# A change to a kernel

A Trainium2 kernel in raw Bass. Each change is traced through the code before it is run; then its result is given, and at the end why.

## The inputs

From the reference program:

~~~python
kernel_name = 'mk_cond_seq_d2_seqx_r8_b1f871'
~~~

The reference program's inputs, by name, type and shape:

~~~text
x: float32 [2, 512, 128]
cond_1024: float32 [2, 128]
L0_cond_norm1_w: float32 [128]
L0_cond_film1_w: float32 [128, 256]
L0_cond_film1_b: float32 [256]
L0_cond_q_w: float32 [128, 128]
L0_cond_q_b: float32 [128]
L0_cond_k_w: float32 [128, 128]
L0_cond_k_b: float32 [128]
L0_cond_v_w: float32 [128, 128]
L0_cond_v_b: float32 [128]
L0_cond_proj_w: float32 [128, 128]
L0_cond_proj_b: float32 [128]
L0_cond_norm2_w: float32 [128]
L0_cond_film2_w: float32 [128, 256]
L0_cond_film2_b: float32 [256]
L0_cond_mlp_w1: float32 [128, 512]
L0_cond_mlp_b1: float32 [512]
L0_cond_mlp_w2: float32 [512, 128]
L0_cond_mlp_b2: float32 [128]
L1_cond_W_ada: float32 [128, 128]
L1_cond_b_ada: float32 [128]
L1_cond_ln1_g: float32 [128]
L1_cond_ln1_b: float32 [128]
L1_cond_Wqkv: float32 [3072, 128]
L1_cond_qn_g: float32 [64]
L1_cond_qn_b: float32 [64]
L1_cond_kn_g: float32 [64]
L1_cond_kn_b: float32 [64]
L1_cond_Wout: float32 [128, 1024]
L1_cond_mlp_g: float32 [128]
L1_cond_mlp_b: float32 [128]
L1_cond_Wgate: float32 [8, 128]
L1_cond_fc1s: float32 [8, 512, 128]
L1_cond_b1s: float32 [8, 512]
L1_cond_fc2s: float32 [8, 128, 512]
L1_cond_b2s: float32 [8, 128]
~~~

## The kernel

This version passes the check below. Parts that the changes do not touch are left out, as marked.

~~~python
from contextlib import ExitStack
import concourse.bass as bass
from concourse import mybir
P = 128
F32 = mybir.dt.float32
F32R = mybir.dt.float32r
BF16 = mybir.dt.bfloat16
I32 = mybir.dt.int32
ALU = mybir.AluOpType
ACT = mybir.ActivationFunctionType
AX = mybir.AxisListType.X
BYTES = {F32: 4, F32R: 4, BF16: 2, I32: 4}
# ... lines 13 to 19 left out
def wait(eng, semaphore, value):
    if isinstance(value, int) and value <= 0:
        return
    eng.wait_ge(semaphore, value)
def spread(ap, shape):
    return ap.unsqueeze(len(shape) - 1).to_broadcast(shape)
def film_attention_then_expert_choice(
# ... lines 27 to 30 left out
    B, N, D = x.shape
    TOK = B * N
    TC = TOK // P
    NC = N // P
    HD = qn_g.shape[0]
    H = Wqkv.shape[0] // 3 // HD
    WC = Wqkv.shape[0] // P
    KC = H * HD // P
    HID = mlp_w1.shape[1]
    HC = HID // P
    E, DD, _ = fc1s.shape
    CAP = TOK // E
    DC = DD // P
    UNITS = H * B
    PER = 4
# ... lines 46 to 54 left out
    with ctx:
        class Area:
            def __init__(self, start):
                self.at = start
            def __call__(self, name, shape, dt=F32):
                size = BYTES[dt]
                for n in shape[1:]:
                    size *= n
                t = nc.alloc_sbuf_tensor_at(name, shape, dt, offset=self.at)
                self.at += (size + 31) // 32 * 32
                return t
        def sem(name):
            return ctx.enter_context(nc.semaphore(name))
        bank = [ctx.enter_context(nc.psum_tensor(f"bank{i}", [P, 512], F32)) for i in range(6)]
        pair = ctx.enter_context(nc.psum_tensor("pair", [P, 2, 512], F32))
        bank += [pair[:, 0, :], pair[:, 1, :]]
        keep = Area((nc.sbuf_base + 31) // 32 * 32)
        ident = keep("ident", [P, P])
        ones_bf = keep("ones_bf", [P, P], BF16)
        before_bf = keep("before_bf", [P, P], BF16)
        iota_row = keep("iota_row", [P, P])
        minus_half = keep("minus_half", [P, TC])
        early_rows = keep("early_rows", [EARLY, P])
        late_rows = keep("late_rows", [NROWS - EARLY, P])
# ... lines 79 to 85 stand in the diff
        table_call = keep("table_call", [P, 2])
        centre = keep("centre", [P, TC])
# ... lines 88 to 95 stand in the diff
        h_T = early("h_T", [P, TOK])
        h_hi = early("h_hi", [P, TOK], F32R)
        h_lo = early("h_lo", [P, TOK], F32R)
        fc_start = early.at
        sq0 = early("sq0", [P, TC, D])
        xn = early("xn", [P, TC, D])
        mlp_start = early.at
        qT0 = early("qT0", [P, TOK])
        kT0 = early("kT0", [P, TOK])
        v0 = early("v0", [P, TC, D])
        oT0 = early("oT0", [P, TOK])
        u0 = Area(mlp_start)("u0", [P, HC, TOK])
        x_mid = early("x_mid", [P, TC, D])
        p0 = early("p0", [P, 2, N])
        pT0 = early("pT0", [P, 2, NC, P])
        soft0 = early("soft0", [P, TC, 3])
        film1 = early("film1", [P, 2 * D])
        film2 = early("film2", [P, 2 * D])
        wq0 = early("wq0", [P, D])
        wk0 = early("wk0", [P, D])
        wv0 = early("wv0", [P, D])
        wp0 = early("wp0", [P, D])
        w10 = early("w10", [P, HID])
        w20 = early("w20", [P, HC, D])
        wada = early("wada", [P, D])
        wada_T = early("wada_T", [P, D])
        wgate = early("wgate", [E, D])
# ... lines 123 to 129 stand in the diff
        fc2_raw = experts("fc2_raw", [P, E, DD])
        fc1_T = experts("fc1_T", [P, E, DD])
        fc2_T = experts("fc2_T", [P, E, DC, D])
# ... lines 133 to 148 stand in the diff
        lows = loop("lows", [P, 2, 2, N], F32R)
# ... lines 150 to 161 stand in the diff
        xa_T = moe2("xa_T", [P, TOK])
        tn_sq = moe2("tn_sq", [P, TC, D])
        y_hi = Area(area_start)("y_hi", [P, E, D], F32R)
        y_lo = Area(area_start + 4 * E * D)("y_lo", [P, E, D], F32R)
        y_sum = Area(area_start + 8 * E * D)("y_sum", [P, 2, D])
        final = Area(area_start + 12 * E * D)("final", [P, TC, D])
        sum_T = Area(area_start + 16 * E * D)("sum_T", [P, TOK])
        xg = moe("xg", [P, E, CAP])
        ug = moe("ug", [P, 2, DC, CAP])
        gate = moe("gate", [P, TC, E])
        gate_x = moe("gate_x", [P, TC, E])
        gate_m = moe("gate_m", [P, 2, TC])
        gate_r = moe("gate_r", [P, TC, E, 2], F32R)
        at_least = moe("at_least", [P, TC, CANDS, E], BF16)
        above = moe("above", [P, TC, E], BF16)
# ... lines 177 to 189 left out
        early_in, late_in, film1_in, film2_in, wada_in, x_loaded, qkv_in, bcast_in, mlp_in, wqkv_in, wout_in, fc_in = (
            sem(n) for n in ("early_in", "late_in", "film1_in", "film2_in", "wada_in", "x_loaded", "qkv_in", "bcast_in", "mlp_in",
                             "wqkv_in", "wout_in", "fc_in"))
        proj_in = sem("proj_in")
        consts = sem("consts")
        act_step, dve_step, pool_step = sem("act_step"), sem("dve_step"), sem("pool_step")
        cols_T, cols_ready, cond_exp, silu_ready, film1_done, ada_done, affine_ready = (
            sem(n) for n in ("cols_T", "cols_ready", "cond_exp", "silu_ready", "film1_done",
                             "ada_done", "affine_ready"))
        norm_in, norm_sq, norm_ss, norm_rstd, norm_done, norm_T, h_act, h_dve, h_split = (
            sem(n) for n in ("norm_in", "norm_sq", "norm_ss", "norm_rstd", "norm_done", "norm_T",
                             "h_act", "h_dve", "h_split"))
        xpb_ready, xmb_ready = sem("xpb_ready"), sem("xmb_ready")
        qkv0_done, q0_ready, k0_ready, v0_ready = (
            sem(n) for n in ("qkv0_done", "q0_ready", "k0_ready", "v0_ready"))
        s0_done, max0_done, exp0_done, p0_ready, pT0_done, pT0_copied, o0_done, o0_copied, proj0_done, mid_ready = (
            sem(n) for n in ("s0_done", "max0_done", "exp0_done", "p0_ready", "pT0_done", "pT0_copied",
                             "o0_done", "o0_copied", "proj0_done", "mid_ready"))
# ... lines 208 to 214 stand in the diff
            sem(n) for n in ("kqT_done", "kq_affine", "highs_done", "lows_done", "q_hi_moved", "split_done",
                             "o_normed"))
        o_rec_done = sem("o_rec_done")
# ... lines 218 to 225 stand in the diff
        tn_means, tn_centred, tn_ss, tn_split = (
            sem(n) for n in ("tn_means", "tn_centred", "tn_ss", "tn_split"))
        digit_step, cmp_done, count_done = sem("digit_step"), sem("cmp_done"), sem("count_done")
        masks_ready, ranks_done, taken_ready, slots_done, slots_ready, hot_dve, hot_pool, gate_split = (
            sem(n) for n in ("masks_ready", "ranks_done", "taken_ready", "slots_done", "slots_ready",
                             "hot_dve", "hot_pool", "gate_split"))
        fcT_done, fcT_copied = sem("fcT_done"), sem("fcT_copied")
        xg_done, xg_ready, wslot_done, wslot_ready, hotT_done, hotT_copied = (
            sem(n) for n in ("xg_done", "xg_ready", "wslot_done", "wslot_ready", "hotT_done",
                             "hotT_copied"))
        sum_copied, sumT_done = sem("sum_copied"), sem("sumT_done")
        fc1_done, gelu_done, fc2_done, y_ready, sum_done, final_ready, stored = (
            sem(n) for n in ("fc1_done", "gelu_done", "fc2_done", "y_ready", "sum_done", "final_ready",
                             "stored"))
        def piece_at(t, p_in, lo=0, hi=P):
            half = p_in % 2 * (N // 2)
# ... lines 242 to 247 stand in the diff
        late_at = lambda name: ROWS[name][0] - EARLY
        early_loads = [(early_rows[ROWS[name][0]:ROWS[name][0] + ROWS[name][1], :], src) for name, src in (
            ("cond", cond), ("norm1_w", as_row(norm1_w)), ("film1_b", as_row(film1_b)), ("q_b", as_row(q_b)),
            ("k_b", as_row(k_b)))]
        late_loads = [(late_rows[late_at(name):late_at(name) + ROWS[name][1], :], src) for name, src in (
# ... lines 253 to 256 left out
        for name, halves in (("kq_g", (kn_g, qn_g)), ("kq_b", (kn_b, qn_b))):
            r = late_at(name)
            for half, v in enumerate(halves):
                late_loads.append((late_rows[r:r + 1, half * HD:half * HD + HD], v.rearrange("(a d) -> a d", a=1)))
        block = ctx.enter_context(nc.Block())
        @block.sync
        def _(sp):
            for dst, src in early_loads:
                sp.dma_start(dst, src).then_inc(early_in, 16)
            sp.dma_start(film1[:, :], film1_w).then_inc(film1_in, 16)
            for t, src in ((wq0, q_w), (wk0, k_w), (wv0, v_w)):
                sp.dma_start(t[:, :], src).then_inc(qkv_in, 16)
            for t, src in ((vb0, v_b), (pb0, proj_b), (mb0, mlp_b2)):
                sp.dma_start(t[:, :], src.rearrange("(a d) -> a d", a=1).to_broadcast([P, D]))\
                  .then_inc(bcast_in, 16)
            sp.dma_start(wada[:, :], W_ada).then_inc(wada_in, 16)
            for dst, src in late_loads:
                sp.dma_start(dst, src).then_inc(late_in, 16)
            sp.dma_start(film2[:, :], film2_w).then_inc(film2_in, 16)
# ... lines 276 to 282 stand in the diff
            sp.wait_ge(w_split, 1)
            sp.dma_start(fc1_raw[:, :, :, :], fc1s.rearrange("e (c p) d -> p e c d", p=P)).then_inc(fc_in, 16)
            sp.dma_start(fc2_raw[:, :, :], fc2s.rearrange("e d h -> d e h")).then_inc(fc_in, 16)
            sp.dma_start(b2_all[:, :, :], b2s.unsqueeze(0).to_broadcast([P, E, D])).then_inc(fc_in, 16)
            for half in range(2):
                sp.wait_ge(final_ready, half + 1)
                sp.dma_start(out[half].rearrange("(c p) d -> p c d", p=P),
                             final[:, half * NC:half * NC + NC, :]).then_inc(stored, 16)
            sp.wait_ge(stored, 32)
        @block.gpsimd
        def _(pool):
            steps = [0]
            def link(ins):
                steps[0] += 1
                ins.then_inc(pool_step, 1)
                pool.wait_ge(pool_step, steps[0])
            link(pool.memset(ident[:, :], 0.0))
            pool.affine_select(out=ident[:, :], in_=ident[:, :], compare_op=ALU.not_equal, fill=1.0, base=0,
                               pattern=[[-1, P]], channel_multiplier=1).then_inc(consts, 1)
            pool.memset(minus_half[:, :], -0.5).then_inc(consts, 1)
            link(pool.memset(ones_bf[:, :], 1.0))
            pool.affine_select(out=before_bf[:, :], in_=ones_bf[:, :], compare_op=ALU.is_gt, fill=0.0, base=0,
# ... lines 305 to 311 stand in the diff
                at = slice(b * NC, b * NC + NC)
                link(pool.tensor_scalar(meansq[:, at], sumsq[:, at], 1.0 / D, eps, ALU.mult, ALU.add))
                pool.tensor_tensor(rstd[:, at], meansq[:, at], minus_half[:, at], ALU.pow).then_inc(norm_rstd, 1)
# ... lines 315 to 319 left out
            bias = lambda t: t[:, :].unsqueeze(1).to_broadcast([P, TC, D])
            pool.tensor_tensor(x_in[:, :, :], x_in[:, :, :], bias(pb0), ALU.add).then_inc(xpb_ready, 1)
            norm_scale(1, 0, EPS0)
            norm_scale(1, 1, EPS0)
            pool.wait_ge(norm_done, 4)
# ... lines 325 to 336 stand in the diff
                wait(pool, ss_done, p + 1)
                wait(pool, normed, p)
                wait(pool, lows_done, p)
# ... lines 340 to 342 left out
            def piece_low(p, p_in):
                wait(pool, highs_done, p + 1)
                wait(pool, scores_done, group_unused(p, p_in))
                pool.tensor_tensor(piece_at(lows, p_in), kq32[:, :, :], piece_at(k_s, p_in).bitcast(F32),
                                   ALU.subtract).then_inc(lows_done, 1)
            def body(i, last=False):
                for j in range(PER):
                    u = i * PER + j
                    if not (last and j >= PER - 2):
# ... lines 352 to 363 left out
            for b in range(B):
                at = slice(b * NC, b * NC + NC)
                pool.wait_ge(tn_means, NC * (b + 1))
# ... lines 367 to 382 left out
        def _(act):
            act.dma_start(x_in[:, :, :], x.rearrange("b (c p) d -> p (b c) d", p=P)).then_inc(x_loaded, 16)
            act.dma_start(wqkv_raw[:, :, :], Wqkv.rearrange("(c p) d -> p c d", p=P)).then_inc(wqkv_in, 16)
# ... lines 386 to 392 left out
            act.activation(silu[:, 0, :], cols[:, 0:B], ACT.Exp, scale=-1.0).then_inc(cond_exp, 1)
            def into_h(k):
# ... lines 395 to 397 left out
                act.activation(h_T[:, 0:N], bank[1][:, :], ACT.Identity, bias=affine[:, k, 1, 0:1],
                               scale=affine[:, k, 0, 0:1]).then_inc(h_act, 1)
# ... lines 400 to 404 left out
            def turned0(g):
                act.wait_ge(pT0_done, g + 1)
                wait(act, o0_done, g - 1)
                act.activation(pT0[:, g % 2, :, :].rearrange("p c n -> p (c n)"), bank[3 + g % 2][:, :],
                               ACT.Copy).then_inc(pT0_copied, 1)
            for g in range(TC):
                act.wait_ge(max0_done, g + 1)
                wait(act, pT0_done, g - 1)
                act.activation(p0[:, g % 2, :], bank[1 + g % 2][:, :], ACT.Exp, bias=soft0[:, g, 0:1],
                               accum_out=soft0[:, g, 1:2]).then_inc(exp0_done, 1)
                if g >= 2:
                    turned0(g - 2)
            turned0(TC - 2)
            turned0(TC - 1)
# ... lines 419 to 437 stand in the diff
                b, c = n // HC, n % HC
                act.wait_ge(u0_done, n + 1)
                act.activation(u0[:, c, b * N:b * N + N], bank[3 + n % 2][:, :], ACT.Gelu,
                               bias=col("mlp_b1", c)).then_inc(gelu0_done, 1)
            act.wait_ge(consts, 2)
            act.activation(table_call[:, 0:1], minus_half[:, 0:1], ACT.Exp)
            act.wait_ge(norm_in, 1)
            square(xn, 0)
            into_h(2)
            act.wait_ge(norm_in, 2)
            square(xn, 1)
            qkv = pair[:, :, :].rearrange("p a (c w) -> p (a c) w", c=2)
            def piece_in(p, p_in):
                wait(act, qkv_done, p + 1)
                wait(act, sq_summed, p)
# ... lines 453 to 465 stand in the diff
                wait(act, kqT_done, p + 1)
# ... lines 467 to 477 stand in the diff
                act.activation(probs_T[:, c % 2, :, :].rearrange("p c n -> p (c n)"), bank[2 + c % 2][:, :],
                               ACT.Copy).then_inc(probs_copied, 1)
            def body(i, first=False, last=False):
                for j in range(PER):
                    u = i * PER + j
                    for c in range(NC):
                        g = u * NC + c
                        if c == 0 and not (last and j >= PER - 2):
                            piece_affine(u + 2)
                        if c == 1 and not (last and j >= PER - 3):
# ... lines 488 to 494 stand in the diff
            piece_affine(0)
            piece_in(1, 1)
            piece_place(0, 0)
# ... lines 498 to 500 left out
            body(0, first=True)
            with act.Fori(1, STEPS - 1) as i:
                body(i)
# ... lines 504 to 524 stand in the diff
            act.wait_ge(tn_means, TC)
            for t in range(TC):
                act.wait_ge(tn_centred, t // NC + 1)
                act.activation(tn_sq[:, t, :], tn[:, t, :], ACT.Square, accum_out=sumsq[:, t:t + 1])\
                   .then_inc(tn_ss, 1)
            for n in range(2 * E):
                act.wait_ge(fcT_done, n + 1)
                dst = fc1_T[:, n, :] if n < E else fc2_T[:, n - E, :, :].rearrange("p c d -> p (c d)")
                act.activation(dst, bank[1 + n % 4][:, :], ACT.Copy).then_inc(fcT_copied, 1)
            for c in range(TC):
                if c == TC - 1:
                    for q in range(2):
                        act.wait_ge(xg_done, q + 1)
                        act.activation(xg[:, 4 * q:4 * q + 4, :].rearrange("p e n -> p (e n)"),
                                       bank[1 + q][:, :], ACT.Identity, bias=col("mlp_b"),
                                       scale=col("mlp_g")).then_inc(xg_ready, 1)
# ... lines 541 to 553 left out
            act.activation(sum_T[:, 0:N], bank[7], ACT.Copy).then_inc(sum_copied, 1)
        @block.vector
        def _(dve):
            steps = [0]
            def link(ins):
                steps[0] += 1
                ins.then_inc(dve_step, 1)
                dve.wait_ge(dve_step, steps[0])
            def sum_squares(k, b):
                dve.wait_ge(norm_sq, 2 * k + b + 1)
                at = slice(b * NC, b * NC + NC)
                dve.tensor_reduce(sumsq[:, at], sq0[:, at, :], AX, ALU.add).then_inc(norm_ss, 1)
            def scaled(k, b, src):
                dve.wait_ge(norm_rstd, 2 * k + b + 1)
                at = slice(b * NC, b * NC + NC)
                dve.tensor_tensor(xn[:, at, :], src[:, at, :], spread(rstd[:, at], [P, NC, D]), ALU.mult)\
                   .then_inc(norm_done, 1)
            def into_h(k):
                dve.wait_ge(norm_T, 2 * k + 2)
                dve.tensor_scalar(h_T[:, N:TOK], bank[2][:, :], affine[:, k, 0, 1:2], affine[:, k, 1, 1:2],
                                  ALU.mult, ALU.add).then_inc(h_dve, 1)
# ... lines 575 to 581 left out
            dve.tensor_tensor(silu[:, 2, :], silu[:, 1, :], cols[:, 0:B], ALU.mult).then_inc(silu_ready, 1)
# ... lines 583 to 607 left out
            for b in range(B):
                dve.wait_ge(qkv0_done, 3 * b + 1)
                dve.tensor_scalar(qT0[:, b * N:b * N + N], bank[3 + b][:, :], col("q_b"), float(D) ** -0.5,
                                  ALU.add, ALU.mult).then_inc(q0_ready, 1)
                dve.wait_ge(qkv0_done, 3 * b + 3)
                dve.tensor_tensor(v0[:, b * NC:b * NC + NC, :],
                                  bank[(7, 0)[b]][:, :].rearrange("p (c d) -> p c d", d=D),
                                  vb0[:, :].unsqueeze(1).to_broadcast([P, NC, D]), ALU.add).then_inc(v0_ready, 1)
# ... lines 616 to 624 left out
            for g in range(TC + 1):
# ... lines 626 to 629 left out
                if g:
# ... lines 631 to 633 left out
                    dve.tensor_scalar(p0[:, k % 2, :], p0[:, k % 2, :], soft0[:, k, 2:3], None, ALU.mult)\
# ... lines 635 to 644 left out
            sum_squares(1, 0)
            batch_out0(1)
            scaled(1, 0, x_mid)
# ... lines 648 to 668 stand in the diff
                dve.wait_ge((h_act, h_dve)[b], 3)
                link(dve.tensor_copy(h_hi[:, at], h_T[:, at]))
                dve.tensor_tensor(h_lo[:, at], h_T[:, at], h_hi[:, at].bitcast(F32), ALU.subtract)\
# ... lines 672 to 674 left out
            scaled(2, 0, xn)
# ... lines 676 to 678 left out
            qkv = pair[:, :, :].rearrange("p a (c w) -> p (a c) w", c=2)
            def piece_ss(p):
                wait(dve, sq_done, p + 1)
                dve.tensor_reduce(qk_ss[:, :, :], qk_sq[:, :, :, :], AX, ALU.add).then_inc(sq_summed, 1)
# ... lines 683 to 686 left out
            def piece_norm(p, p_in):
# ... lines 688 to 690 left out
                dve.tensor_tensor(qk_n[:, p_in % 2, :, :, :],
                                  qkv[:, :, 0:2 * HD].rearrange("p c (t d) -> p c t d", d=HD),
                                  spread(qk_rstd[:, :, :], [P, NC, 2, HD]), ALU.mult).then_inc(normed, 1)
            def piece_high(p, p_in):
                wait(dve, kq_affine, p + 1)
                wait(dve, scores_done, group_unused(p, p_in))
                dve.tensor_copy(piece_at(k_s, p_in), kq32[:, :, :]).then_inc(highs_done, 1)
                wait(dve, highs_done, p + 1)
                dve.tensor_copy(piece_at(q_s, p_in, 0, HD), piece_at(k_s, p_in, HD, P).bitcast(F32))\
                   .then_inc(q_hi_moved, 1)
            def piece_low(p, p_in):
                wait(dve, lows_done, p + 1)
                dve.tensor_copy(piece_at(q_s, p_in, HD, P), piece_at(lows, p_in, HD, P).bitcast(F32))
                wait(dve, q_hi_moved, p + 1)
                dve.tensor_copy(piece_at(k_s, p_in, HD, P), piece_at(k_s, p_in, 0, HD).bitcast(F32))\
                   .then_inc(split_done, 1)
            def chunk_max(g, s):
# ... lines 708 to 727 stand in the diff
                        if c == 1 and not (last and j >= PER - 3):
                            piece_ss(u + 3)
                        if c == 2 and not (last and j >= PER - 2):
                            piece_low(u + 2, j + 2)
                        if c == 3 and not (last and j >= PER - 3):
                            piece_norm(u + 3, j + 3)
            piece_ss(0)
            scaled(2, 1, xn)
# ... lines 736 to 744 left out
            piece_low(1, 1)
            piece_norm(2, 2)
            body(0, first=True)
# ... lines 748 to 764 stand in the diff
                dve.memset(cand[:, c, :], start).then_inc(digit_step, 1)
            dve.memset(thr[:, :], 0).then_inc(digit_step, 1)
            dve.wait_ge(xaT_done, 2)
            dve.tensor_copy(xa_T[:, N:TOK], bank[6]).then_inc(xaT_dve, 1)
            logits = bank[7][:, 0:TC * E].rearrange("p (c e) -> p c e", e=E)
            dve.wait_ge(logits_done, 1)
            link(dve.tensor_reduce(gate_m[:, 0, :], logits, AX, ALU.max))
            dve.tensor_tensor(gate_x[:, :, :], logits, spread(gate_m[:, 0, :], [P, TC, E]), ALU.subtract)\
               .then_inc(logits_sub, 1)
            dve.wait_ge(gate_exp, 1)
            link(dve.tensor_reduce(gate_m[:, 0, :], gate_x[:, :, :], AX, ALU.add))
            link(dve.reciprocal(gate_m[:, 1, :], gate_m[:, 0, :]))
            link(dve.tensor_tensor(gate[:, :, :], gate_x[:, :, :], spread(gate_m[:, 1, :], [P, TC, E]), ALU.mult))
# ... lines 778 to 780 left out
            def settle(n, slot):
                done = INITS + OPS * n
                dve.wait_ge(digit_step, done - 1)
                for half in range(2):
                    at = slice(half * NC, half * NC + NC)
# ... lines 786 to 789 left out
                dve.tensor_scalar(next_offset[:, :, :], offset[:, slot, :, :], 1.0 / (1 << DIGIT), None,
                                  ALU.mult).then_inc(digit_step, 1)
                dve.tensor_scalar(offset[:, 1 - slot, :, :], offset[:, slot, :, :], 1.0 / (1 << DIGIT), None,
                                  ALU.mult).then_inc(digit_step, 1)
# ... lines 794 to 798 left out
                dve.scalar_tensor_tensor(out=hit[:, :, :], in0=counts, scalar=CAP - 0.5,
                                         in1=offset[:, slot, 0:1, :].to_broadcast([P, CANDS, E]),
                                         op0=ALU.is_ge, op1=ALU.mult).then_inc(digit_step, 1)
# ... lines 802 to 826 left out
            dve.tensor_tensor(taken[:, :, :], rank[:, :, :], above[:, :, :], ALU.add).then_inc(taken_ready, 1)
# ... lines 828 to 834 left out
            dve.tensor_scalar(slot_of[:, :, :], slot_of[:, :, :], NOWHERE, None, ALU.add).then_inc(slots_ready, 1)
# ... lines 836 to 854 left out
            dve.tensor_copy(sum_T[:, N:TOK], bank[5][:, :]).then_inc(sum_copied, 1)
            for half in range(2):
                dve.wait_ge(sumT_done, half + 1)
# ... lines 858 to 861 left out
        def _(pe):
            def turn4(dst, srcs):
                for n, s in enumerate(srcs):
                    last = pe.transpose(dst[:, n * P:n * P + P], s, ident[:, :])
                return last
            pe.wait_ge(consts, 1)
# ... lines 868 to 891 left out
            def turn_norm(k, b):
                pe.wait_ge(norm_done, 2 * k + b + 1)
                turn4(bank[1 + b], [xn[:, b * NC + c, :] for c in range(NC)]).then_inc(norm_T, 1)
# ... lines 895 to 917 left out
            def turn0(g):
# ... lines 919 to 922 left out
                turn4(bank[3 + g % 2], [p0[:, g % 2, c * P:c * P + P] for c in range(NC)]).then_inc(pT0_done, 1)
# ... lines 924 to 952 left out
                    proj0(0)
            proj0(1)
            pe.wait_ge(wqkv_in, 16)
# ... lines 956 to 967 stand in the diff
            pe.wait_ge(mlp_in, 32)
            pe.wait_ge(h_act, 2)
            def up0(n):
                b, c = n // HC, n % HC
                if n == HC:
                    pe.wait_ge(h_dve, 2)
                wait(pe, gelu0_done, n - 1)
                pe.matmul(bank[3 + n % 2][:, :], w10[:, c * P:c * P + P], h_T[:, b * N:b * N + N],
# ... lines 976 to 982 stand in the diff
                        last = pe.matmul(bank[(7, 0)[b]][:, c * D:c * D + D],
                                         u0[:, k, (b * NC + c) * P:(b * NC + c + 1) * P], w20[:, k, :],
# ... lines 985 to 990 left out
                up0(n)
            down0(1)
# ... lines 993 to 999 stand in the diff
                wait(pe, v_taken, p)
# ... lines 1001 to 1008 stand in the diff
                wait(pe, kq_affine, p)
                turn4(bank[5], [qk_n[:, p_in % 2, 2 * c + h, :, :].rearrange("p t d -> p (t d)")
                                for h in range(2) for c in range(2)]).then_inc(kqT_done, 1)
            def scores(g, u, c, j):
                if c == 0:
                    wait(pe, split_done, u + 2 - j % 2)
                wait(pe, exp_done, g - 1)
                at, slot, h = slice(c * P, c * P + P), j // 2, j % 2
                pe.matmul(bank[c % 2][:, :], q_s[:, slot, h, at], k_s[:, slot, h, :], start=True, stop=False)
                pe.matmul(bank[c % 2][:, :], q_s[0:HD, slot, h, at], lows[0:HD, slot, h, :],
                          start=False, stop=True).then_inc(scores_done, 1)
            def turn_probs(g, c):
                wait(pe, exp_done, g + 1)
                wait(pe, probs_copied, g - 1)
                turn4(bank[2 + c % 2], [probs[:, c % 2, k * P:k * P + P] for k in range(NC)])\
                    .then_inc(probsT_done, 1)
            def mix(g, u, c, slot):
                wait(pe, probs_copied, g + 1)
                if c == 0:
# ... lines 1028 to 1034 stand in the diff
                for j in range(PER):
                    u = i * PER + j
                    for c in range(NC):
                        g = u * NC + c
                        scores(g, u, c, j)
                        if c == 0 and not (last and j >= PER - 2):
# ... lines 1041 to 1043 left out
                        if not (first and j == 0 and c < 3):
                            back = u if c == 3 else u - 1
                            mix(g - 3, back, (c + 1) % NC, j if c == 3 else (j - 1) % PER)
                        if c == 0 and not (last and j >= PER - 3):
                            project(u + 3, j + 3, 2 * i + (j + 3) // PER * 2)
# ... lines 1049 to 1059 left out
            G = UNITS * NC
            turn_probs(G - 2, 0)
            mix(G - 3, UNITS - 1, 1, PER - 1)
# ... lines 1063 to 1080 stand in the diff
            def logits(b):
                pe.wait_ge((xaT_act, xaT_dve)[b], 1)
                for c in range(b * NC, b * NC + NC):
# ... lines 1084 to 1104 stand in the diff
            def turn_experts(n):
                wait(pe, fcT_copied, n - 3)
                src = [fc1_raw[:, n, c, :] for c in range(4)] if n < E else \
                    [fc2_raw[:, n - E, c * P:c * P + P] for c in range(4)]
                turn4(bank[1 + n % 4], src).then_inc(fcT_done, 1)
# ... lines 1110 to 1208 left out
def kernel(**inputs):
# ... lines 1210 to 1214 left out
    for name in _INS:
        a = np.ascontiguousarray(inputs[name])
        arrays[f"in_{name}_dram"] = a
        args.append(nc.dram_tensor(f"in_{name}_dram", a.shape, mybir.dt.from_np(a.dtype),
                                   kind="ExternalInput").ap())
# ... lines 1220 to 1223 left out
~~~

## The check

Each version is built for the chip and then run in the instruction-level simulator with its race detector on. The run must end, and the outputs must be finite and agree with the reference within bounds. A version can fail by a data race, a semaphore race, a deadlock, NaN or inf, wrong values, a read of memory that it has not written, or a refusal by the build. The simulator fills memory that was never written with NaN and refuses most reads of bytes that still belong to an earlier tile.

## Change 1, to the kernel above

~~~diff
--- before.py
+++ after.py
@@ -79,7 +79,6 @@
         cols = keep("cols", [P, NROWS])
         affine = keep("affine", [P, 3, 2, B])
         silu = keep("silu", [P, 3, B])
-        x_blk = keep("x_blk", [P, TC, D])
         x_att = keep("x_att", [P, TC, D])
         wout_T = keep("wout_T", [P, KC, D])
         wgate_T = keep("wgate_T", [P, E])
@@ -88,8 +87,6 @@
         sumsq = keep("sumsq", [P, TC])
         meansq = keep("meansq", [P, TC])
         rstd = keep("rstd", [P, TC])
-        o_start = keep.at
-        o_all = keep("o_all", [P, TC, H * HD])
         area_start = keep.at
         early = Area(area_start)
         x_in = early("x_in", [P, TC, D])
@@ -123,7 +120,8 @@
         vb0 = early("vb0", [P, D])
         pb0 = early("pb0", [P, D])
         mb0 = early("mb0", [P, D])
-        wqkv_T = early("wqkv_T", [P, H, 3, HD])
+        wout = early("wout", [P, H * HD])
+        w_all = early("w_all", [P, H, 2 * HD + D])
         wmean = early("wmean", [P, H, 2])
         experts = Area(fc_start)
         fc1_raw = experts("fc1_raw", [P, E, DC, D])
@@ -133,16 +131,17 @@
         b2_all = experts("b2_all", [P, E, D])
         loop = Area(max(early.at, experts.at))
         wqkv_raw = Area(loop.at)("wqkv_raw", [P, WC, D])
-        w_hi = loop("w_hi", [P, H, 3 * HD], F32R)
-        w_lo = loop("w_lo", [P, H, 3 * HD], F32R)
+        w_start = loop.at
+        w_hi = loop("w_hi", [P, H, 2 * HD + D], F32R)
+        w_lo = loop("w_lo", [P, H, 2 * HD + D], F32R)
         loop2_start = loop.at
         qk_sq = loop("qk_sq", [P, NC, 2, HD])
         qk_ss = loop("qk_ss", [P, NC, 2])
         qk_ms = loop("qk_ms", [P, NC, 2])
         qk_rstd = loop("qk_rstd", [P, NC, 2])
         qk_n = loop("qk_n", [P, 2, NC, 2, HD])
-        v_new = loop("v_new", [P, 2, NC, HD])
-        v_s = loop("v_s", [P, PER, NC, HD + 1])
+        v_new = loop("v_new", [P, 2, NC, D])
+        v_s = loop("v_s", [P, PER, NC, D])
         kq32 = loop("kq32", [P, 2, N // 2])
         q_s = loop("q_s", [P, 2, 2, N], F32R)
         k_s = loop("k_s", [P, 2, 2, N], F32R)
@@ -150,12 +149,12 @@
         negmax = loop("negmax", [P, 4])
         probs = loop("probs", [P, 2, N])
         probs_T = loop("probs_T", [P, 2, NC, P])
+        row_sum = loop("row_sum", [P, 2, NC])
         o_rec = loop("o_rec", [P, NC])
-        oT = Area(loop2_start)("oT", [P, 2, KC, P])
         moe = Area(loop2_start)
-        moe2 = Area(loop2_start - 2 * 4 * H * 3 * HD)
-        onehot_T = Area(o_start)("onehot_T", [P, E, TOK], F32R)
+        moe2 = Area(w_start)
         onehot = moe("onehot", [P, TC, E, CAP], F32R)
+        onehot_T = moe("onehot_T", [P, E, TOK], F32R)
         tn = moe2("tn", [P, TC, D])
         tn_hi = moe2("tn_hi", [P, TC, D], F32R)
         tn_lo = moe2("tn_lo", [P, TC, D], F32R)
@@ -208,7 +207,6 @@
         u0_done, gelu0_done, y0_done = sem("u0_done"), sem("gelu0_done"), sem("y0_done")
         wT_done, wT_copied, w_summed, w_centred, w_split = (
             sem(n) for n in ("wT_done", "wT_copied", "w_summed", "w_centred", "w_split"))
-        woT_done, woT_copied = sem("woT_done"), sem("woT_copied")
         qkv_done, sq_done, ss_done, rstd_done, normed, v_taken, v_placed = (
             sem(n) for n in ("qkv_done", "sq_done", "ss_done", "rstd_done", "normed", "v_taken", "v_placed"))
         kqT_done, kq_affine, highs_done, lows_done, q_hi_moved, split_done, o_normed = (
@@ -218,8 +216,6 @@
         sq_summed = sem("sq_summed")
         scores_done, max_done, exp_done, probsT_done, probs_copied, pv_done = (
             sem(n) for n in ("scores_done", "max_done", "exp_done", "probsT_done", "probs_copied", "pv_done"))
-        oT_done, oT_act, oT_dve, out_done, att_ready = (
-            sem(n) for n in ("oT_done", "oT_act", "oT_dve", "out_done", "att_ready"))
         xaT_done, xaT_act, xaT_dve, logits_done, logits_sub, gate_exp, gate_ready = (
             sem(n) for n in ("xaT_done", "xaT_act", "xaT_dve", "logits_done", "logits_sub", "gate_exp",
                              "gate_ready"))
@@ -242,6 +238,10 @@
             return t[lo:hi, p_in // 2 % 2, :, half:half + N // 2]
         def group_unused(p, p_in):
             return 4 * (p - 2) if p_in % 2 == 0 else 4 * (p - 3)
+        def attended(b):
+            return UNITS - (B - 1 - b) * PER // B
+        QK_BANKS, WOUT_BANKS, V_BANKS = 2 * KC // 4, KC // 4, H // 4
+        W_BANKS = QK_BANKS + WOUT_BANKS + V_BANKS
         def col(name, i=0):
             return cols[:, ROWS[name][0] + i:ROWS[name][0] + i + 1]
         as_row = lambda v: v.rearrange("(a d) -> a d", d=P)
@@ -276,7 +276,7 @@
             sp.dma_start(wp0[:, :], proj_w).then_inc(proj_in, 16)
             sp.dma_start(w10[:, :], mlp_w1).then_inc(mlp_in, 16)
             sp.dma_start(w20[:, :, :], mlp_w2.rearrange("(c p) d -> p c d", p=P)).then_inc(mlp_in, 16)
-            sp.dma_start(o_all[:, 0, :], Wout).then_inc(wout_in, 16)
+            sp.dma_start(wout[:, :], Wout).then_inc(wout_in, 16)
             sp.dma_start(wgate[:, :], Wgate).then_inc(wout_in, 16)
             sp.wait_ge(qkv_done, 1)
             sp.wait_ge(h_split, 2)
@@ -305,7 +305,6 @@
                                pattern=[[1, P]], channel_multiplier=-1).then_inc(consts, 1)
             pool.iota(iota_row[:, :], [[1, P]], base=0, channel_multiplier=0,
                       allow_small_or_imprecise_dtypes=True).then_inc(consts, 1)
-            pool.memset(v_s[:, :, :, HD:HD + 1], 1.0).then_inc(consts, 1)
             pool.wait_ge(consts, 2)
             def norm_scale(k, b, eps):
                 pool.wait_ge(norm_ss, 2 * k + b + 1)
@@ -325,12 +324,13 @@
             pool.tensor_tensor(x_mid[:, :, :], x_mid[:, :, :], bias(mb0), ALU.add).then_inc(xmb_ready, 1)
             pool.wait_ge(w_summed, 1)
             for t in range(2):
-                last = pool.tensor_tensor(wqkv_T[:, :, t, :], wqkv_T[:, :, t, :],
+                at = slice(t * HD, t * HD + HD)
+                last = pool.tensor_tensor(w_all[:, :, at], w_all[:, :, at],
                                           spread(wmean[:, :, t], [P, H, HD]), ALU.add)
             last.then_inc(w_centred, 1)
             pool.wait_ge(w_centred, 2)
-            pool.tensor_tensor(w_lo[:, :, :], wqkv_T[:, :, :, :].rearrange("p h t d -> p h (t d)"),
-                               w_hi[:, :, :].bitcast(F32), ALU.subtract).then_inc(w_split, 1)
+            pool.tensor_tensor(w_lo[:, :, :], w_all[:, :, :], w_hi[:, :, :].bitcast(F32), ALU.subtract)\
+                .then_inc(w_split, 1)
             norm_scale(2, 0, EPS1)
             norm_scale(2, 1, EPS1)
             def piece_scale(p):
@@ -419,19 +419,24 @@
             for b in range(B):
                 act.wait_ge(mid_ready, b + 1)
                 square(x_mid, b)
-            for n in range(WC // 4 + KC // 4):
-                if n < WC // 4:
-                    act.wait_ge(wT_done, n + 1)
-                    kind, h0 = (1, 0, 2)[n * 4 // KC], n * 8 % H
-                    act.activation(wqkv_T[:, h0:h0 + 8, kind, :],
-                                   bank[(6, 7)[n % 2]][:, :].rearrange("p (h d) -> p h d", d=HD), ACT.Copy)\
+            for n in range(W_BANKS):
+                act.wait_ge(wT_done, n + 1)
+                src = bank[(6, 7)[n % 2]]
+                if n < QK_BANKS:
+                    t, h0 = (1, 0)[n * 4 // KC], n * 8 % H
+                    act.activation(w_all[:, h0:h0 + 8, t * HD:t * HD + HD],
+                                   src[:, :].rearrange("p (h d) -> p h d", d=HD), ACT.Copy)\
                        .then_inc(wT_copied, 1)
+                elif n < QK_BANKS + WOUT_BANKS:
+                    m = n - QK_BANKS
+                    act.activation(wout_T[:, 4 * m:4 * m + 4, :].rearrange("p c d -> p (c d)"), src[:, :],
+                                   ACT.Copy).then_inc(wT_copied, 1)
                 else:
-                    act.wait_ge(wT_done, n + 1)
-                    m = n - WC // 4
-                    act.activation(wout_T[:, 4 * m:4 * m + 4, :].rearrange("p c d -> p (c d)"),
-                                   bank[(6, 7)[n % 2]][:, :], ACT.Copy).then_inc(wT_copied, 1)
-            act.wait_ge(wT_done, WC // 4 + KC // 4 + 1)
+                    m = n - QK_BANKS - WOUT_BANKS
+                    act.activation(w_all[:, 4 * m:4 * m + 4, 2 * HD:2 * HD + D],
+                                   src[:, :].rearrange("p (h d) -> p h d", d=D), ACT.Copy)\
+                       .then_inc(wT_copied, 1)
+            act.wait_ge(wT_done, W_BANKS + 1)
             act.activation(wgate_T[:, :], bank[6][:, 0:E], ACT.Copy).then_inc(wT_copied, 1)
             into_h(1)
             for n in range(B * HC):
@@ -453,13 +458,13 @@
                 act.activation(qk_sq[:, :, :, :].rearrange("p c t d -> p c (t d)"), qkv[:, :, 0:2 * HD],
                                ACT.Square).then_inc(sq_done, 1)
                 wait(act, v_placed, p - 1)
-                act.activation(v_new[:, p_in % 2, :, :], qkv[:, :, 2 * HD:3 * HD], ACT.Copy)\
+                act.activation(v_new[:, p_in % 2, :, :], qkv[:, :, 2 * HD:2 * HD + D], ACT.Copy)\
                    .then_inc(v_taken, 1)
             def piece_place(p, p_in):
                 wait(act, v_taken, p + 1)
                 wait(act, pv_done, 4 * p - 8)
                 heads, chunks = p_in // 2 % 2 * 2, p_in % 2 * 2
-                act.activation(v_s[:, heads:heads + 2, chunks:chunks + 2, 0:HD],
+                act.activation(v_s[:, heads:heads + 2, chunks:chunks + 2, :],
                                v_new[:, p_in % 2, :, :].rearrange("p (c h) d -> p h c d", h=2), ACT.Copy)\
                    .then_inc(v_placed, 1)
             def piece_affine(p):
@@ -467,11 +472,13 @@
                 wait(act, lows_done, p)
                 act.activation(kq32[:, :, :].rearrange("p h n -> p (h n)"), bank[5][:, :], ACT.Identity,
                                bias=col("kq_b"), scale=col("kq_g")).then_inc(kq_affine, 1)
-            def chunk_exp(g, c):
+            def chunk_exp(g, u, c, j):
                 wait(act, max_done, g + 1)
+                if c == 0:
+                    wait(act, o_rec_done, u - 1)
                 wait(act, probsT_done, g - 1)
-                act.activation(probs[:, c % 2, :], bank[c % 2][:, :], ACT.Exp, bias=negmax[:, c:c + 1])\
-                   .then_inc(exp_done, 1)
+                act.activation(probs[:, c % 2, :], bank[c % 2][:, :], ACT.Exp, bias=negmax[:, c:c + 1],
+                               accum_out=row_sum[:, j % 2, c:c + 1]).then_inc(exp_done, 1)
             def copy_probs(g, c):
                 wait(act, probsT_done, g + 1)
                 wait(act, pv_done, g - 1)
@@ -488,7 +495,7 @@
                             piece_in(u + 3, j + 3)
                         if not (first and j == 0 and c < 2):
                             copy_probs(g - 2, c)
-                        chunk_exp(g, c)
+                        chunk_exp(g, u, c, j)
                         if c == 3 and not (last and j >= PER - 2):
                             piece_place(u + 2, j + 2)
             piece_in(0, 0)
@@ -504,21 +511,14 @@
             body(STEPS - 1, last=True)
             copy_probs(UNITS * NC - 2, 0)
             copy_probs(UNITS * NC - 1, 1)
-            def negated_mean(t):
-                act.wait_ge(att_ready, t + 1)
-                act.activation(tn_sq[:, t, :], x_att[:, t, :], ACT.Identity, scale=-1.0 / D,
-                               accum_out=centre[:, t:t + 1]).then_inc(tn_means, 1)
-            for t in range(TC):
-                act.wait_ge(oT_done, 2 * t + 1)
-                wait(act, out_done, t - 1)
-                act.activation(oT[:, t % 2, 0:4, :].rearrange("p c n -> p (c n)"), bank[2 * (t % 2)][:, :],
-                               ACT.Copy).then_inc(oT_act, 1)
-                if t == NC + 2:
+            for b in range(B):
+                act.wait_ge(o_normed, attended(b))
+                for t in range(b * NC, b * NC + NC):
+                    act.activation(tn_sq[:, t, :], x_att[:, t, :], ACT.Identity, scale=-1.0 / D,
+                                   accum_out=centre[:, t:t + 1]).then_inc(tn_means, 1)
+                if b == 0:
                     act.wait_ge(xaT_done, 1)
                     act.activation(xa_T[:, 0:N], bank[6], ACT.Copy).then_inc(xaT_act, 1)
-                if t:
-                    negated_mean(t - 1)
-            negated_mean(TC - 1)
             act.wait_ge(logits_sub, 1)
             act.activation(gate_x[:, :, :], gate_x[:, :, :], ACT.Exp).then_inc(gate_exp, 1)
             act.activation(table_call[:, 1:2], minus_half[:, 0:1], ACT.Gelu_apprx_tanh)
@@ -648,21 +648,22 @@
             sum_squares(1, 1)
             scaled(1, 1, x_mid)
             into_h(1)
-            dve.wait_ge(wT_copied, WC // 4)
-            link(dve.tensor_reduce(wmean[:, :, :], wqkv_T[:, :, 0:2, :], AX, ALU.add, negate=True))
+            dve.wait_ge(wT_copied, QK_BANKS)
+            link(dve.tensor_reduce(wmean[:, :, :],
+                                   w_all[:, :, 0:2 * HD].rearrange("p h (t d) -> p h t d", d=HD), AX, ALU.add, negate=True))
             dve.tensor_scalar(wmean[:, :, :], wmean[:, :, :], 1.0 / HD, None, ALU.mult).then_inc(w_summed, 1)
             dve.wait_ge(w_centred, 1)
-            dve.tensor_copy(w_hi[:, :, :], wqkv_T[:, :, :, :].rearrange("p h t d -> p h (t d)"))\
-               .then_inc(w_centred, 1)
+            dve.wait_ge(wT_copied, W_BANKS)
+            dve.tensor_copy(w_hi[:, :, :], w_all[:, :, :]).then_inc(w_centred, 1)
             def block_out(b):
                 at = slice(b * NC, b * NC + NC)
                 dve.wait_ge(y0_done, b + 1)
                 dve.wait_ge(xmb_ready, 1)
-                link(dve.tensor_tensor(x_blk[:, at, :], x_mid[:, at, :],
+                link(dve.tensor_tensor(x_att[:, at, :], x_mid[:, at, :],
                                        bank[(7, 0)[b]][:, :].rearrange("p (c d) -> p c d", d=D), ALU.add))
-                link(dve.tensor_reduce(centre[:, at], x_blk[:, at, :], AX, ALU.add, negate=True))
+                link(dve.tensor_reduce(centre[:, at], x_att[:, at, :], AX, ALU.add, negate=True))
                 link(dve.tensor_scalar(centre[:, at], centre[:, at], 1.0 / D, None, ALU.mult))
-                dve.tensor_tensor(xn[:, at, :], x_blk[:, at, :], spread(centre[:, at], [P, NC, D]), ALU.add)\
+                dve.tensor_tensor(xn[:, at, :], x_att[:, at, :], spread(centre[:, at], [P, NC, D]), ALU.add)\
                    .then_inc(norm_in, 1)
             def split_h(b):
                 at = slice(b * N, b * N + N)
@@ -708,20 +709,24 @@
                 wait(dve, scores_done, g + 1)
                 dve.tensor_reduce(negmax[:, s:s + 1], bank[s % 2][:, :], AX, ALU.max, negate=True)\
                    .then_inc(max_done, 1)
-            def unit_out(u, b, head):
-                o = bank[4][:, 0:NC * (HD + 1)].rearrange("p (c w) -> p c w", c=NC)
+            def unit_out(u, slot, b):
+                o = bank[4][:, :].rearrange("p (c d) -> p c d", d=D)
                 wait(dve, pv_done, 4 * u + 4)
-                dve.reciprocal(o_rec[:, :], o[:, :, HD]).then_inc(o_rec_done, 1)
+                dve.reciprocal(o_rec[:, :], row_sum[:, slot, :]).then_inc(o_rec_done, 1)
                 wait(dve, o_rec_done, u + 1)
-                dve.tensor_tensor(o_all[:, b * NC:b * NC + NC, bass.ds(head * HD, HD)], o[:, :, 0:HD],
-                                  spread(o_rec[:, :], [P, NC, HD]), ALU.mult).then_inc(o_normed, 1)
+                wait(dve, o_normed, u)
+                for c in range(NC):
+                    at = x_att[:, b * NC + c, :]
+                    last = dve.scalar_tensor_tensor(out=at, in0=o[:, c, :], scalar=o_rec[:, c:c + 1], in1=at,
+                                                    op0=ALU.mult, op1=ALU.add)
+                last.then_inc(o_normed, 1)
             def body(i, first=False, last=False):
                 for j in range(PER):
                     u = i * PER + j
                     for c in range(NC):
                         g = u * NC + c
                         if c == 3 and not (first and j == 0):
-                            unit_out(u - 1, (j + 3) // 2 % 2, 2 * i + ((j - 1) % 2 if j else -1))
+                            unit_out(u - 1, (j + 1) % 2, (j + 3) // 2 % 2)
                         chunk_max(g, c)
                         if c == 0 and not (last and j >= PER - 2):
                             piece_high(u + 2, j + 2)
@@ -748,17 +753,8 @@
             with dve.Fori(1, STEPS - 1) as i:
                 body(i)
             body(STEPS - 1, last=True)
-            unit_out(UNITS - 1, B - 1, H - 1)
-            for t in range(TC + 1):
-                if t < TC:
-                    dve.wait_ge(oT_done, 2 * t + 2)
-                    wait(dve, out_done, t - 1)
-                    dve.tensor_copy(oT[:, t % 2, 4:8, :].rearrange("p c n -> p (c n)"),
-                                    bank[2 * (t % 2) + 1][:, :]).then_inc(oT_dve, 1)
-                if t:
-                    dve.wait_ge(out_done, t)
-                    dve.tensor_tensor(x_att[:, t - 1, :], x_blk[:, t - 1, :], bank[4 + (t - 1) % 2][:, 0:D],
-                                      ALU.add).then_inc(att_ready, 1)
+            unit_out(UNITS - 1, 1, B - 1)
+            dve.wait_ge(o_normed, UNITS)
             for c in range(CANDS):
                 start = (c + 1) << (BITS - DIGIT)
                 dve.memset(offset[:, 0, c, :], float(start)).then_inc(digit_step, 1)
@@ -956,12 +952,24 @@
             pe.wait_ge(wout_in, 32)
             pe.wait_ge(o0_copied, 2)
             pe.wait_ge(mid_ready, 1)
-            for n in range(WC // 4 + KC // 4):
+            for n in range(W_BANKS):
                 wait(pe, wT_copied, n - 1)
-                src = [wqkv_raw[:, 4 * n + c, :] for c in range(4)] if n < WC // 4 else \
-                    [o_all[:, 0, (4 * (n - WC // 4) + c) * P:(4 * (n - WC // 4) + c + 1) * P] for c in range(4)]
-                turn4(bank[6 + n % 2], src).then_inc(wT_done, 1)
-            pe.wait_ge(wT_copied, WC // 4 + KC // 4)
+                dst = bank[6 + n % 2]
+                if n < QK_BANKS:
+                    last = turn4(dst, [wqkv_raw[:, 4 * n + c, :] for c in range(4)])
+                elif n < QK_BANKS + WOUT_BANKS:
+                    at = (n - QK_BANKS) * 4
+                    last = turn4(dst, [wout[:, (at + c) * P:(at + c + 1) * P] for c in range(4)])
+                else:
+                    if n == QK_BANKS + WOUT_BANKS:
+                        pe.wait_ge(wT_copied, QK_BANKS + WOUT_BANKS)
+                    for k in range(4):
+                        h = (n - QK_BANKS - WOUT_BANKS) * 4 + k
+                        part = slice(h % 2 * HD, h % 2 * HD + HD)
+                        last = pe.matmul(dst[:, k * D:k * D + D], wqkv_raw[part, 2 * KC + h // 2, :],
+                                         wout_T[part, h // 2, :], start=True, stop=True)
+                last.then_inc(wT_done, 1)
+            pe.wait_ge(wT_copied, W_BANKS)
             pe.transpose(bank[6][:, 0:E], wgate[:, :], ident[0:E, 0:E]).then_inc(wT_done, 1)
             turn_norm(1, 0)
             turn_norm(1, 1)
@@ -976,7 +984,7 @@
                           start=True, stop=True).then_inc(u0_done, 1)
             def down0(b):
                 pe.wait_ge(gelu0_done, HC * (b + 1))
-                pe.wait_ge(wT_copied, WC // 4 + KC // 4)
+                pe.wait_ge(wT_copied, W_BANKS)
                 pe.wait_ge(mid_ready, 2)
                 for c in range(NC):
                     for k in range(HC):
@@ -993,7 +1001,7 @@
             turn_norm(2, 0)
             pe.wait_ge(h_split, 1)
             pe.wait_ge(w_split, 1)
-            pe.wait_ge(wT_copied, WC // 4 + KC // 4 + 1)
+            pe.wait_ge(wT_copied, W_BANKS + 1)
             qkv = pair[:, :, :].rearrange("p a (c w) -> p (a c) w", c=2)
             def project(p, p_in, head):
                 wait(pe, normed, p)
@@ -1001,8 +1009,9 @@
                 for c in range(2):
                     at = (p_in // 2 % 2 * NC + p_in % 2 * 2 + c) * P
                     for n, (h_part, w_part) in enumerate(((h_hi, w_hi), (h_hi, w_lo), (h_lo, w_hi))):
-                        last = pe.matmul(qkv[:, 2 * c:2 * c + 2, 0:3 * HD], h_part[:, at:at + P],
-                                         w_part[:, bass.ds(head, 2), :], start=(n == 0), stop=(n == 2))
+                        last = pe.matmul(pair[:, c, :], h_part[:, at:at + P],
+                                         w_part[:, bass.ds(head, 2), :].rearrange("p h w -> p (h w)"),
+                                         start=(n == 0), stop=(n == 2))
                 last.then_inc(qkv_done, 1)
             def turn_piece(p, p_in):
                 wait(pe, normed, p + 1)
@@ -1028,7 +1037,7 @@
                     wait(pe, v_placed, u + 2 - slot % 2)
                     wait(pe, o_normed, u)
                 for k in range(NC):
-                    last = pe.matmul(bank[4][:, c * (HD + 1):(c + 1) * (HD + 1)], probs_T[:, c % 2, k, :],
+                    last = pe.matmul(bank[4][:, c * D:c * D + D], probs_T[:, c % 2, k, :],
                                      v_s[:, slot, k, :], start=(k == 0), stop=(k == NC - 1))
                 last.then_inc(pv_done, 1)
             def body(i, first=False, last=False):
@@ -1063,18 +1072,8 @@
             turn_probs(G - 1, 1)
             mix(G - 2, UNITS - 1, 2, PER - 1)
             mix(G - 1, UNITS - 1, 3, PER - 1)
-            def turn_out(t):
-                if t < 2:
-                    pe.wait_ge(o_normed, UNITS)
-                else:
-                    pe.wait_ge(oT_act, t - 1)
-                    pe.wait_ge(oT_dve, t - 1)
-                for half in range(2):
-                    turn4(bank[2 * (t % 2) + half],
-                          [o_all[:, t, (4 * half + c) * P:(4 * half + c + 1) * P] for c in range(4)])\
-                        .then_inc(oT_done, 1)
             def turn_tokens(b):
-                pe.wait_ge(att_ready, NC * (b + 1))
+                pe.wait_ge(o_normed, attended(b))
                 if b:
                     pe.wait_ge(xaT_act, 1)
                 turn4(bank[6], [x_att[:, b * NC + c, :] for c in range(NC)]).then_inc(xaT_done, 1)
@@ -1084,21 +1083,8 @@
                     last = pe.matmul(bank[7][:, c * E:c * E + E], xa_T[:, c * P:c * P + P], wgate_T[:, :],
                                      start=True, stop=True)
                 return last
-            turn_out(0)
-            for t in range(TC):
-                if t + 1 < TC:
-                    turn_out(t + 1)
-                pe.wait_ge(oT_act, t + 1)
-                pe.wait_ge(oT_dve, t + 1)
-                wait(pe, att_ready, t - 1)
-                for k in range(KC):
-                    last = pe.matmul(bank[4 + t % 2][:, 0:D], oT[:, t % 2, k, :], wout_T[:, k, :],
-                                     start=(k == 0), stop=(k == KC - 1))
-                last.then_inc(out_done, 1)
-                if t == NC + 1:
-                    turn_tokens(0)
-                if t == NC + 3:
-                    logits(0)
+            turn_tokens(0)
+            logits(0)
             turn_tokens(1)
             logits(1).then_inc(logits_done, 1)
             pe.wait_ge(fc_in, 48)
~~~

### Trace

1. The diff in order, with D=128, HD=64, H=16, KC=8, WC=24, B=2, N=512, NC=4, TC=8, UNITS=32 and E=8 (sizes implied by the printed slices).
 - Keep area: `x_blk` and `o_all` go; `x_att` stays.
 - Early area: `wout` and `w_all` [P,16,256] replace `wqkv_T`.
 - Loop area: `w_hi`/`w_lo` widen to 256 per head; `v_new`/`v_s` become D wide; `row_sum` is new; `oT` goes; `onehot_T` moves to `moe`.
 - Semaphores `woT_*`, `oT_*`, `out_done`, `att_ready` go; helpers `attended` and `W_BANKS` appear.
 - SP loads `wout`. Pool drops the ones memset (one `consts` increment) and centres `w_all`.
 - ACT: ten weight copies, V widths, `accum_out` into `row_sum`, new tail.
 - DVE: later wait before `w_hi`, `block_out` into `x_att`, new `unit_out`, new tail.
 - PE: V·Wout matmuls, 512-wide `project`, D-wide `mix`, new tail.

2. Bank loop counts: QK_BANKS=4, WOUT_BANKS=2, V_BANKS=4, W_BANKS=10. PE trip n waits `wT_copied` n-1, so bank 6+n%2 was emptied from trip n-2. For n=0, t=1 and h0=0; for n=1, h0=8; for n=2, t=0 and h0=0; for n=3, h0=8. This matches the old kinds (1,0). At n=6 PE waits 6, so both `wout_T` copies precede their use. After n=9 it waits 10, then the `wgate` turn makes 11; ACT waits `wT_done` 11. The counts agree.

3. V matmuls: `wqkv_raw[part, 2 * KC + h // 2, :]` is chunk 16+h//2, the old V chunks. K=64, M=128 inputs; the moving side `wout_T[part, h // 2, :]` has the same rows of Wout transposed. The output is [input, output] for head h, copied to `w_all[:, h, 128:256]`. Algebraically this folds the output projection into V. For odd h both operands start at partition 64, a legal row position.

4. Do even and odd heads collide in PSUM? They use row tiles 0 and 64 and write one bank with no wait between. The Trainium skill's page on PSUM states that two TensorE writes from different row tiles of one tiling mode into one bank and quadrant can collide. That is a hardware hazard the code leaves open: nothing printed separates k=0 from k=1. Within the PE queue, the tensor engine page has MATMULs start and complete in program order, and the columns are disjoint, so values are settled for an execution that keeps that order. Whether the check models row-tile overlap is not shown; this remains the chief risk.

5. `wqkv_raw` shares its start with `w_hi`. Does DVE overwrite rows PE still reads? The added `dve.wait_ge(wT_copied, W_BANKS)` means ACT copied bank n=9, hence PE finished n=9. The copy also sees all V columns of `w_all`. Pool's centring touches columns 0:128, while ACT's V copies write 128:256: disjoint bytes. Pool reads the whole of `w_all` for `w_lo` after `w_centred` 2, which follows that DVE wait.

6. Could that DVE wait hang? DVE has already passed `into_h(1)`, which needs `norm_T` 4, and PE issues those turns only after `wT_copied` 10. The added wait is already met.

7. Early bytes from fc_start: up to `mb0` 48224, `wout` to 52320, `w_all` to 68704, `wmean` to 68832. Experts end at 69632, so the loop area still begins there. The `b2_all` DMA (65536..69632) covers the tail of `w_all` and `wmean`; SP first does `sp.wait_ge(w_split, 1)`, after Pool's last read. `wout` is read only by PE before then.

8. Space: keep falls 4096+32768, `w_hi`/`w_lo` gain 8192, `onehot_T` adds 32768 to `moe`, so the `moe` end rises 4 KiB. Printed parts: about 11 KiB keep, 16 KiB for `x_in` and h, 68 KiB experts, 32 KiB weights, 64 KiB onehots, 8 KiB `xg`/`ug`: about 199 KiB plus small tiles. Lines 177 to 189 and the base are left out, so the total cannot be formed.

9. `project` writes `pair[:, c, :]`, 512 fp32, exactly one bank. Two heads of 256 keep the (a c) w view, so q/k norm reads 0:128 and V reads 128:256. `v_s[:, slot, k, :]` is D wide and `bank[4]` holds 4×128=512. Each group in that bank closes before the next starts.

10. `row_sum`: unit u writes slot j%2; `unit_out(u - 1, (j + 1) % 2, ...)` reads the same parity, and unit 31 reads slot 1. Reuse by unit u waits `o_rec_done` u-1, the reciprocal of unit u-2: u=2 waits 1, u=31 waits 30. Is that a cycle? DVE reaches unit u-2's reciprocal at unit u-1, c=3, ahead of unit u's first max; its `pv_done` 4u-4 comes from PE at g=4u-2. No cycle. The read follows exp through `exp_done`, `probs_copied` and `pv_done`.

11. `unit_out` in place: `in0` is PSUM, `in1` SBUF, so only one PSUM input. `wait(dve, o_normed, u)` orders the accumulation after the previous unit; `o_rec_done` u+1 covers the scalar. Overwriting `o_rec` is ordered because `mix` at c=0 waits `o_normed` u before feeding `pv_done`. The same wait protects `bank[4]`. `block_out` fills `x_att` under `link` first.

12. Tail: `attended(0)`=32-4//2=30. Batch 0's last unit is 29 (i=7, j=1), giving count 30; `attended(1)`=32. ACT's `tn_sq`, Pool's `tn` and `xa_T` lie over `w_hi`/`w_lo`; the last `project(31)` is issued at unit 28, and unit 29's `pv_done` comes later on PE. `bank[6]` was emptied by `normed` and `v_taken` for piece 31 by then. `turn_tokens(1)` waits `xaT_act` 1 before reusing it.

13. Tail cycles: PE turns batch 0 at 30, ACT copies, PE does logits(0), then waits 32, which DVE reaches without PE's tail. DVE then takes `xaT_done` 2. `tn_means` reaches 8. No circle. DVE's memsets into `moe` wait `o_normed` 32.

14. Removed `consts` increment: printed waits ask for at most 2 of the remaining 4. Any other waiters would be in left-out lines. `onehot_T` lies over loop buffers, used long after unit 31.

15. Weighing: the printed counts, aliases and slots close. The riskiest new bytes are `w_hi` over `wqkv_raw`, closed by `dve.wait_ge(wT_copied, W_BANKS)`. The row-tile pair in step 4 and the unformed space total remain as possible, not certain, faults. The forecast is a pass, with a bank conflict as the leading alternative.

Verdict before the run: it passes the check (chance of passing: 73 in 100).

### Result

The version failed with a data race.

~~~text
PsumBankConflict: PSUM bank conflict (core 0): PE WRITE(pair) and the earlier PE WRITE(pair) both use PSUM bank 6, partitions 0-31, and nothing orders them: the earlier instruction is PE instruction #133 and engine PE is only synchronized with PE instructions through #132. PSUM collision: two Tensor Engine matmuls from different row tiles (stationary operands at SBUF partitions 0 and 64, tiling mode 64x128) write the same PSUM bank quadrant (partitions 0-127 and 0-127) without ordering. The PE array runs different row tiles of one tiling mode concurrently; on trn2 this is NRT error 1004 (PSUM_COLLISION) at 4 or more fp32 columns per matmul and silently wrong sums at 1-2 columns.
Prior Instruction I-2254 :  PE Matmult wait:S[wT_copied]>=6 out=[dt.float32@pair_set:[[1024, 128], [1, 128]]] in=[dt.float32@wout_T_60_set:[[1024, 64], [1, 128]], dt.float32@wqkv_raw_104_set+2048:[[3072, 64], [1, 128]]] start_tensor_calc=True stop_tensor_calc=True tile_size=(64, 128) tile_position=(0, 0) 
Current Instruction I-2255 :  PE Matmult out=[dt.float32@pair_set+128:[[1024, 128], [1, 128]]] in=[dt.float32@wout_T_60_set+65536:[[1024, 64], [1, 128]], dt.float32@wqkv_raw_104_set+198656:[[3072, 64], [1, 128]]] start_tensor_calc=True stop_tensor_calc=True tile_size=(64, 128) tile_position=(64, 0) 
~~~

## Trying a fix

Step 4 located this: the even and odd heads of one V bank. Prior I-2254, at SBUF partition 0, writes the first 128 columns of bank 6. Current I-2255, at partition 64, writes the next 128. A repair must give each bank heads of one parity, in the PE fill and the ACT copy alike.

~~~diff
--- before.py
+++ after.py
@@ -434,5 +434,7 @@
                 else:
                     m = n - QK_BANKS - WOUT_BANKS
-                    act.activation(w_all[:, 4 * m:4 * m + 4, 2 * HD:2 * HD + D],
+                    h0 = m // 2 * 8
+                    heads = w_all[:, h0:h0 + 8, 2 * HD:2 * HD + D].rearrange("p (k t) d -> p t k d", t=2)
+                    act.activation(heads[:, m % 2, :, :],
                                    src[:, :].rearrange("p (h d) -> p h d", d=D), ACT.Copy)\
                        .then_inc(wT_copied, 1)
@@ -965,5 +967,6 @@
                         pe.wait_ge(wT_copied, QK_BANKS + WOUT_BANKS)
                     for k in range(4):
-                        h = (n - QK_BANKS - WOUT_BANKS) * 4 + k
+                        m = n - QK_BANKS - WOUT_BANKS
+                        h = m // 2 * 8 + 2 * k + m % 2
                         part = slice(h % 2 * HD, h % 2 * HD + HD)
                         last = pe.matmul(dst[:, k * D:k * D + D], wqkv_raw[part, 2 * KC + h // 2, :],
~~~

Trips 6 and 8 now fill bank 6 from row tile 0, and trips 7 and 9 fill bank 7 from row tile 64. Each bank keeps one row tile, and its refill still waits for the ACT copy. Heads 0 to 15 each occur once and every semaphore count stays. The new risk is the strided destination view. Left-out waits and the new tail could still hide a second fault, so a pass is likely but not sure. Chance of passing: 76 in 100.

The patched version passed the check.

The pass confirms that no row-tile conflict is reported any more and that the regrouped heads give right values through the strided `heads` view; the patched version was not run on a chip. It cures the fault: bank 6 gets row tile 0 and bank 7 row tile 64 in the V trips. No wait is added and nothing of the change is given up. The two hunks belong together, and neither was tested alone. The sentence before the patch that a repair "must give each bank heads of one parity" was too strict: a wait that orders the matmuls of the two row tiles would also have removed the fault.

## Why change 1 failed

The rule stands in both the message and the Trainium skill's PSUM page: two TensorE writes from different row tiles of one tiling mode into one bank and quadrant need an order that software supplies, and disjoint columns do not help. The page measured error 1004 at four or more columns. Each matmul here writes 128, so by that measurement a run on the chip could end with the same error. Before the change these rows of `wqkv_raw` and Wout in `o_all[:, 0, :]` were only transposed, over all 128 partitions, and the output projection contracted full 128-row chunks of `wout_T`, so no second row tile arose.

The trace in hindsight. Step 4 found the exact pair and called it the chief risk, but weakened it with a false argument: "Within the PE queue, the tensor engine page has MATMULs start and complete in program order, and the columns are disjoint, so values are settled". Ordered starts and ends do not exclude overlap: the same page's row-tiling section shows matmuls of different row tiles running concurrently, about 4 ns apart. The PSUM page names this case as one that software must order.

Step 4's remark "Whether the check models row-tile overlap is not shown" was true of the printed text, but the check runs a race detector and counts a data race as a failure, so an unordered pair should have weighed more against a pass. Step 15 then left it among the "possible, not certain, faults", while the code gives h=0 and h=1 one `dst` with no wait between them, on every schedule.

Step 3's "a legal row position" is true but settles only the placement. The byte sums of step 7, the differences of step 8 and the counts of steps 2 and 10 hold.

To carry over. When a change adds matmuls whose operands start in different row tiles of one tiling mode, as with K=64 at partitions 0 and 64, check that no two row tiles write the same PSUM bank and quadrant unless a wait or an explicit drain orders them; queue order and disjoint columns do not suffice.
